# A change to a kernel

A Trainium2 kernel in raw Bass. Each change is traced through the code before it is run; then its result is given, and at the end why.

## The inputs

From the reference program:

~~~python
kernel_name = 'mk_seq_postln_d2_jaxref_r8_462d90'
~~~

The reference program's inputs, by name, type and shape:

~~~text
L0_attn_x: float32 [4, 1024, 128]
L0_attn_gamma: float32 [128]
L0_attn_w_q: float32 [128, 1024]
L0_attn_w_kv: float32 [128, 2048]
L0_attn_null_kv: float32 [16, 4, 64]
L0_attn_q_scale: float32 [64]
L0_attn_k_scale: float32 [64]
L0_attn_w_out: float32 [1024, 128]
L0_ffn_router_w: float32 [8, 128]
L0_ffn_gate_w: float32 [8, 352, 128]
L0_ffn_up_w: float32 [8, 352, 128]
L0_ffn_down_w: float32 [8, 128, 352]
L1_attn_q_weight: float32 [128, 16, 8]
L1_attn_v_weight: float32 [128, 16, 8]
L1_attn_out_w: float32 [128, 128]
L1_attn_out_b: float32 [128]
L1_ffn_gate_w: float32 [128, 16]
L1_ffn_gate_b: float32 [16]
L1_ffn_shared_wg: float32 [128, 64]
L1_ffn_shared_wu: float32 [128, 64]
L1_ffn_shared_wd: float32 [64, 128]
L1_ffn_experts_wg: float32 [16, 128, 64]
L1_ffn_experts_wu: float32 [16, 128, 64]
L1_ffn_experts_wd: float32 [16, 64, 128]
~~~

## The kernel

This version passes the check below. Parts that the changes do not touch are left out, as marked.

~~~python
from contextlib import ExitStack
import numpy as np
import concourse.bass as bass
from concourse import mybir
F32 = mybir.dt.float32
BF16 = mybir.dt.bfloat16
I32 = mybir.dt.int32
U32 = mybir.dt.uint32
ALU = mybir.AluOpType
ACT = mybir.ActivationFunctionType
AX = mybir.AxisListType
P = 128
# ... lines 13 to 16 left out
HG = 4
NG = H // HG
TURNS = NB * NG
KW = HG * DH
NKEY = SEQ + NNULL
NKT = (NKEY + P - 1) // P
# ... lines 23 to 42 left out
TAB = HG * NKT + TT * HG
# ... lines 44 to 46 left out
def constants():
# ... lines 48 to 54 left out
    for g in range(NG):
        h = slice(g * HG, g * HG + HG)
# ... lines 57 to 78 left out
    return {
# ... lines 80 to 83 left out
        "c_gk": bits(gk.reshape(P, NKEY)), "c_edge": bits(edge), "c_selr": bits(selr.reshape(6 * HG, 4, P)),
# ... lines 85 to 87 left out
def build(nc, a, out):
    ctx = ExitStack()
    with ctx:
        def sb(name, shape, dt=F32, scope=ctx):
            return scope.enter_context(nc.sbuf_tensor(name, shape, dt))
# ... lines 93 to 98 left out
        half = sb("half", [P, 2, 64])
# ... lines 100 to 108 left out
        class Norm:
# ... lines 110 to 120 left out
            def vector_stats(self, dve, src, n):
# ... lines 122 to 125 left out
                hold(dve)
# ... lines 127 to 130 left out
                nc.vector.tensor_scalar(self.vareps[:, self.slot(n)], self.mv[:, self.slot(n), :, 1], EPS, None, ALU.add).then_inc(self.var, 1)
            def vector_shift(self, n):
                nc.vector.tensor_scalar(self.minus[:], self.mv[:, 0, :, 0], -1.0, None, ALU.mult).then_inc(self.neg, 1)
            def pool_shift(self, pool, n):
                pool.wait_ge(self.var, n + 1)
                nc.gpsimd.tensor_tensor(self.rstd[:, 0], self.vareps[:, 0], half[:, 0, 0:NB], ALU.pow).then_inc(self.root, 1)
                pool.wait_ge(self.root, n + 1)
                hold(pool)
                pool.wait_ge(self.neg, n - self.since + 1)
                hold(pool)
                nc.gpsimd.tensor_tensor(self.shift[:], self.minus[:], self.rstd[:, 0], ALU.mult).then_inc(self.moved, 1)
# ... lines 142 to 147 left out
            def vector_apply(self, dve, src, dst, n):
                dve.wait_ge(self.root, n + 1)
                for b in range(NB):
                    last = nc.vector.tensor_scalar(dst[:, b, :], src[:, b, :], self.mv[:, self.slot(n), b, 0:1],
                                                   self.rstd[:, self.slot(n), b:b + 1], ALU.subtract, ALU.mult)
# ... lines 153 to 156 left out
            def pool(self, pool, n):
                pool.wait_ge(self.var, n + 1)
                nc.gpsimd.tensor_tensor(self.rstd[:, self.slot(n)], self.vareps[:, self.slot(n)], half[:, 0, 0:NB], ALU.pow).then_inc(self.root, 1)
# ... lines 160 to 168 left out
        with ExitStack() as sc:
            def s1(name):
                spent.append(nc.alloc_semaphore(name))
                return spent[-1]
            wt = sb("wts", [P, 2, 3 * KW], F32, sc)
            wo = sb("wo", [P, 2, 2, D], F32, sc)
            tabs = sb("tabs", [P, NG, TAB], F32, sc)
            GK = sb("GK", [P, NKEY], BF16, sc)
            E = sb("E", [P, TT, 2, 2, DH], BF16, sc)
            selr = sb("selr", [6 * HG, 4, P], BF16, sc)
            nvt = sb("nvt", [NNULL, NG, KW], F32, sc)
            nkT = sb("nkT", [P, 2 * NG, NNULL], F32, sc)
            scl = sb("scl", [P, 3], F32, sc)
            sums = sb("sums", [P, 2, 32], F32, sc)
            ones = sb("ones", [P, 32], F32, sc)
            rows_n = sb("rows_n", [P, 512], F32, sc)
            rows_d = sb("rows_d", [P, 512], F32, sc)
            w1qt = sb("w1qt", [P, D], F32, sc)
            w1v = sb("w1v", [P, D], F32, sc)
            w1m = sb("w1m", [P, D], F32, sc)
            blk = sb("blk", [P, D], F32, sc)
            nks = sb("nks", [H * NNULL, 2, DH], F32, sc)
            nk2 = sb("nk2", [H * NNULL, 2, DH], F32, sc)
            nkss = sb("nkss", [H * NNULL, 2], F32, sc)
            gam = sb("gam", [P, 1], F32, sc)
            xnt = nc.dram_tensor("xnt", (P, NB, TT, P), F32).ap()
            xnst = sb("xnst", [P, 2, NB, P], F32, sc)
            xT = sb("xT", [P, 2, NKEY], F32, sc)
            keyb = sb("keyb", [P, 2, HG * NKT], F32, sc)
            raw = sb("qkraw", [P, 2, 4, 512], F32, sc)
            sq = sb("sq", [P, 4, 512], F32, sc)
# ... lines 200 to 205 stand in the diff
            RT = sb("RT", [6 * HG, SEQ], BF16, sc)
            GQ = sb("GQ", [P, 2, 2, SEQ], BF16, sc)
            QT = sb("QT", [P, 2, 2, SEQ], F32, sc)
            KT = sb("KT", [P, 2, 2, NKEY], F32, sc)
            V = sb("V", [P, 2, NKT, KW], F32, sc)
            Psum = sb("Psum", [P, 2, 2, SEQ], F32, sc)
            Pr = [sb(f"P{i}", [P, 2, NQ[i + 1]], F32, sc) for i in range(4)]
            OT = sb("OT", [P, 2, SEQ], F32, sc)
            rden = sb("rden", [P, 2, 4, 4], F32, sc)
            part = sb("part", [P, 2, 2, 4, D], F32, sc)
            S = [ps(f"S{i}", [P, SEQ], F32, sc) for i in range(2)]
            O = ps("O", [P, SEQ], F32, sc)
            W = [ps(f"W{i}", [P, 512], F32, sc) for i in range(2)]
            ld_x, ld_w, ld_c, ld_f = [s1(f"ld_x{b}") for b in range(NB)], s1("ld_w"), s1("ld_c"), s1("ld_f")
            ld_xw, ld_wo = [s1(f"ld_xw{i}") for i in range(2)], [s1(f"ld_wo{i}") for i in range(2)]
            consts = s1("consts")
            scale_ok, null_ss, null_rn, null_k, null_t, null_te = (
                s1("scale_ok"), s1("null_ss"), s1("null_rn"), s1("null_k"), s1("null_t"), s1("null_te"))
            st_xn, xnt_mm, xnt_ok, ld_rows = [s1(f"st_xn{i}") for i in range(2)], s1("xnt_mm"), s1("xnt_ok"), s1("ld_rows")
            g_mm, g_ok, m_mm, m_ok = s1("g_mm"), s1("g_ok"), s1("m_mm"), s1("m_ok")
            prep_mm, prep_ev = s1("prep_mm"), [s1(f"prep_ev{i}") for i in range(2)]
# ... lines 227 to 232 stand in the diff
            PAST_OUT, PAST_ADD, PAST_SUM = 12, 16, 2
            def probs(p, jt):
                return Psum[:, p] if jt == 0 else Pr[(jt - 1) % 4][:]
            AT = {"P00": "0b", "P01": "0b", "P02": "1b", "P03": "2a", "N0": "3b", "T0": "4b", "V3": "4b", "P10": "5a", "P11": "5b",
                  "P12": "6a", "P13": "6b", "V0": "7a", "V1": "8a", "N1": "8b", "T1": "9b", "V2": "9b", "E0": "10b",
                  "R0": "11a", "S00": "12b", "S01": "12b", "S02": "13b", "S03": "13b", "E1": "14b",
                  "R1": "15a", "S10": "16a", "S11": "16b", "S12": "18a", "S13": "18a"}
            BANK = dict(zip(AT, (0, 1, 1, 0, 0, 0, 1, 1, 0, 1, 0, 1, 0, 1, 0, 1, 1, 0, 0, 1, 0, 1, 1, 0, 1, 0, 0, 1)))
            PREP = tuple(AT)
            PROJ = (("P00", "P01", "P02", "P03"), ("P10", "P11", "P12", "P13"))
            NORMS, TURNED, EDGE, ROOTS = ("N0", "N1"), ("T0", "T1"), ("E0", "E1"), ("R0", "R1")
            VALS = ("V0", "V1", "V2", "V3")
            SPREAD = (("S00", "S01", "S02", "S03"), ("S10", "S11", "S12", "S13"))
            PAIR_BEFORE = {"P03": (1, 1), "N0": (1, 2), "T0": (1, 3), "V3": (1, 3), "R0": (0, 1), "S00": (0, 2), "S01": (0, 2),
                           "S02": (0, 3), "S03": (0, 3)}
            PREP_BEFORE = (("T1", "E0", ("R0", None), ("S00", "S01")), ("P00", "P02", ("P03", None), ("N0", None)))
            def prepared(n, k):
                return len(PREP) * n + PREP.index(k) + 1
            def emptied(n, k):
                same = [j for j in PREP if BANK[j] == BANK[k]]
                return len(same) * n + same.index(k) + 1
            def formed(t, p, j):
                return PAST_OUT + 12 * t + 6 * p + j + 1
# ... lines 256 to 264 stand in the diff
            def bcast(ap, shape):
                return ap.broadcast_to(shape)
            block = sc.enter_context(nc.Block())
            @block.sync
            def _(sp):
                def load_batch(b):
                    sp.dma_start(X[:, :, b, :], a["x"][:, :, b, :]).then_inc(ld_x[b], 16)
                def load_rows(b):
                    sp.dma_start(xT[:, b % 2, NNULL:NKEY].rearrange("p (c n) -> p c n", n=P), xnt[:, b]).then_inc(ld_rows, 16)
                def load_weights(n, r):
                    sp.dma_start(wt[:, r, :], a["w_qkv"][:, bass.ds(n % NG, 1), :].rearrange("p a n -> p (a n)")).then_inc(ld_xw[r], 16)
                def load_out(n, r):
                    sp.dma_start(wo[:, r], a["w_out"][:, bass.ds((n % NG) * 2, 2), :]).then_inc(ld_wo[r], 16)
                def clear(t):
                    sp.dma_start(xg.rearrange("(t p r) d -> p t r d", t=TURNS, p=P)[:, bass.ds(t, 1)].rearrange("p t r d -> p (t r) d"),
                                 zero[:].unsqueeze(1).broadcast_to([P, ZR, D])).then_inc(st_z, 16)
                    sp.dma_start(yg.rearrange("(t p r) d -> p t r d", t=TURNS, p=P)[:, bass.ds(t, 1)].rearrange("p t r d -> p (t r) d"),
                                 zero[:].unsqueeze(1).broadcast_to([P, ZR, D])).then_inc(st_zy, 16)
                load_batch(0)
                sp.dma_start(idf[:], a["c_idf"]).then_inc(ld_f, 16)
                sp.dma_start(gam[:], a["gamma"]).then_inc(ld_f, 16)
                load_weights(0, 0)
                sp.dma_start(scl[:, 0:1], a["q_scale"]).then_inc(ld_c, 16)
                sp.dma_start(scl[:, 1:2], a["k_scale"]).then_inc(ld_c, 16)
                sp.dma_start(sums[:], a["c_pair"]).then_inc(ld_c, 16)
                sp.dma_start(nks[:, 0, :], a["null_k"]).then_inc(ld_c, 16)
                sp.dma_start(nvt[:], a["null_v"]).then_inc(ld_c, 16)
                load_batch(1)
                for dst, src in ((idb, "c_idb"), (tabs, "c_tab"), (selr, "c_selr"), (rank, "c_rank"), (GK, "c_gk"), (E, "c_edge")):
# ... lines 294 to 321 left out
            def _(pe):
                pe.sem_inc(pv, STEPS)
                pe.sem_inc(out_mm, PAST_OUT)
                def free_for_prep(n, k, alone):
                    bank = BANK[k]
# ... lines 327 to 332 left out
                    before = [j for j in PREP[:PREP.index(k)] if BANK[j] == bank]
                    if before:
                        pe.wait_ge(prep_ev[bank], emptied(n, before[-1]))
                    elif not isinstance(n, int) or n:
                        pe.wait_ge(prep_ev[bank], emptied(n - 1, SPREAD[1][2 + bank]))
                def project(n, r, lap, c, j, alone):
# ... lines 339 to 347 left out
                    nc.tensor.matmul(W[BANK[k]][:], wt[:, r, at:at + P], xT[:, n // NG % 2, NNULL + 512 * c:NNULL + 512 * c + 512],
                                     start=True, stop=True).then_inc(prep_mm, 1)
                def norms(n, c, alone):
# ... lines 351 to 353 left out
                    for j in range(4):
                        last = nc.tensor.matmul(W[BANK[k]][32 * j:32 * j + 32, :], sums[:, j % 2, :], sq[:, j, :], start=True, stop=True)
                    last.then_inc(prep_mm, 1)
                def norms_turned(n, c, alone):
                    k = TURNED[c]
                    free_for_prep(n, k, alone)
                    pe.wait_ge(prep_ev[BANK[NORMS[c]]], emptied(n, NORMS[c]))
                    for u in range(4):
                        last = nc.tensor.transpose(W[BANK[k]][:, u * P:(u + 1) * P], rows_n[:, u * P:(u + 1) * P], idf[:])
                    last.then_inc(prep_mm, 1)
                def vals(n, r, j, alone):
                    k = VALS[j]
                    free_for_prep(n, k, alone)
                    for i in range(2):
                        o = W[BANK[k]][:, i * KW:(i + 1) * KW]
# ... lines 369 to 371 left out
                def edges(n, c, alone):
# ... lines 373 to 375 left out
                    w = W[BANK[k]][:].bitcast(BF16).rearrange("p (a n) -> p a n", a=2)
# ... lines 377 to 380 left out
                def roots(n, r, c, alone):
# ... lines 382 to 384 left out
                    w = W[BANK[k]][:].bitcast(BF16)
                    for u in range(4):
                        last = nc.tensor.transpose(w[0:6 * HG, u * P:(u + 1) * P], R[:, 4 * c + u].rearrange("p a b -> p (a b)"), idb[:])
                    if c == 0:
                        last = nc.tensor.matmul(W[BANK[k]][0:NNULL, KW:2 * KW], xT[:, n // NG % 2, SEQ:NKEY], wt[:, r, 2 * KW:], start=True, stop=True)
                    last.then_inc(prep_mm, 1)
                def spread(n, c, j, alone):
                    k = SPREAD[c][j]
                    free_for_prep(n, k, alone)
                    if j == 0:
                        pe.wait_ge(prep_ev[BANK[ROOTS[c]]], emptied(n, ROOTS[c]))
                    nc.tensor.matmul(W[BANK[k]][:], selr[:, j, :], RT[:, 512 * c:512 * c + 512], start=True, stop=True).then_inc(prep_mm, 1)
                def prepare(n, r, lap, at, alone=False):
                    for c in range(2):
                        for j in range(4):
                            if AT[PROJ[c][j]] == at:
                                project(n, r, lap, c, j, alone)
                        if AT[NORMS[c]] == at:
                            norms(n, c, alone)
                        if AT[TURNED[c]] == at:
                            norms_turned(n, c, alone)
                    for j in range(4):
                        if AT[VALS[j]] == at:
                            vals(n, r, j, alone)
                    for c in range(2):
                        if AT[EDGE[c]] == at:
                            edges(n, c, alone)
                        if AT[ROOTS[c]] == at:
                            roots(n, r, c, alone)
                        for j in range(4):
                            if AT[SPREAD[c][j]] == at:
                                spread(n, c, j, alone)
                def scores(t, r, p, jt):
# ... lines 418 to 422 left out
                    if jt == 0:
                        for k in SPREAD[1][2 * p:2 * p + 2]:
                            pe.wait_ge(prep_ev[BANK[k]], emptied(t, k))
                    lag = 2 if jt >= 6 else 1
                    for c in range(0, n, 512):
                        w = min(512, n - c)
                        for hh in range(2):
                            d = slice(hh * DH, (hh + 1) * DH)
                            if c == 0:
                                pe.wait_ge(exp_ok, 2 * STEPS * t + 2 * (STEPS + s - lag) + hh + 1)
                                hold(pe)
# ... lines 434 to 441 left out
                def values(t, r, p, jt):
                    s = p * NKT + jt
                    m = min(P, NKEY - jt * P)
                    if s == 0:
                        pe.wait_ge(prep_ev[BANK["R0"]], emptied(t, "R0"))
                        pe.wait_ge(prep_ev[BANK["V2"]], emptied(t, "V2"))
# ... lines 448 to 451 left out
                    hold(pe)
# ... lines 453 to 460 left out
                def masses(t, p, ahead):
                    pe.wait_ge(add_ok, PAST_ADD + 16 * t + 8 * p + 8)
                    if ahead:
                        pe.wait_ge(prep_ev[0], emptied(t + 1 + p, PREP_BEFORE[p][0]))
# ... lines 465 to 472 left out
                def masses_turned(t, p, ahead):
                    pe.wait_ge(out_ev[0], stored(t, p, 0, 1))
                    if ahead:
                        pe.wait_ge(prep_ev[1], emptied(t + 1 + p, PREP_BEFORE[p][1]))
# ... lines 477 to 483 left out
                def outputs(t, r, lap, p, half_, ahead):
                    if half_ == 0 and p == 0:
                        pe.wait_ge(ld_wo[r], 16 * (lap + 1))
                    for bank in range(2):
                        k = PREP_BEFORE[p][2 + half_][bank]
                        if ahead and k:
                            pe.wait_ge(prep_ev[bank], emptied(t + 1 + p, k))
# ... lines 491 to 493 left out
                    hold(pe)
# ... lines 495 to 543 left out
                for s in range(STEPS + 1):
                    prepare(0, 0, 0, f"{s}a", True)
                    prepare(0, 0, 0, f"{s}b", True)
                    if s == 2:
# ... lines 548 to 556 left out
                        pe.wait_ge(consts, 3)
                    for h in AT_LAPS.get(s, ()):
# ... lines 559 to 567 left out
            def _(act):
                credit(act, ot_ok)
                act.sem_inc(exp_ok, 2 * STEPS)
                def evict(n, c, j):
                    k = PROJ[c][j]
                    act.wait_ge(prep_mm, prepared(n, k))
                    if not isinstance(n, int) or n:
                        act.wait_ge(prep_ev[BANK[SPREAD[c][j]]], emptied(n - 1, SPREAD[c][j]))
                    hold(act)
                    nc.scalar.copy(raw[:, c, j, :], W[BANK[k]][:]).then_inc(prep_ev[BANK[k]], 1)
                def square(n, c, j):
                    k = PROJ[c][j]
                    act.wait_ge(prep_ev[BANK[k]], emptied(n, k))
# ... lines 581 to 584 left out
                    hold(act)
                    nc.scalar.activation(sq[:, j, :], raw[:, c, j, :], ACT.Square).then_inc(sq_ok, 1)
                def edges_out(n, r, c):
                    k = EDGE[c]
                    act.wait_ge(prep_mm, prepared(n, k))
                    nc.scalar.copy(GQ[:, r, :, 512 * c:512 * c + 512],
                                   W[BANK[k]][:].bitcast(BF16).rearrange("p (a n) -> p a n", a=2)).then_inc(prep_ev[BANK[k]], 1)
                def prepare(n, r, s):
                    for c in range(2):
                        for j in range(4):
                            if AT[PROJ[c][j]][:-1] == str(s):
                                evict(n, c, j)
                                square(n, c, j)
                        if AT[EDGE[c]][:-1] == str(s):
                            edges_out(n, r, c)
                def weights(t, r, p, jt):
                    s = p * NKT + jt
                    n, at = NQ[jt], SHALF(jt)
                    m = min(P, NKEY - jt * P)
                    if s == 0:
                        act.wait_ge(tab_ok, t + 1)
                    if jt == 0:
                        act.wait_ge(out_mm, formed(t - 1, p, 0))
                    elif jt <= 4:
                        act.wait_ge(pv, STEPS * t + STEPS + s - 4)
                        act.wait_ge(add_ok, PAST_ADD + 16 * t + 8 * p + jt - 4)
                    else:
                        act.wait_ge(pv, STEPS * t + STEPS + s - 3)
                        act.wait_ge(add_ok, PAST_ADD + 16 * t + 8 * p + jt - 4)
                    for hh in range(2):
                        act.wait_ge(qk, 2 * STEPS * t + 2 * s + hh + 1)
                        hold(act)
                        nc.scalar.activation(probs(p, jt)[0:m, hh, 0:n], S[hh][0:m, at:at + n], ACT.Exp,
                                             bias=keyb[0:m, r, (2 * p + hh) * NKT + jt:(2 * p + hh) * NKT + jt + 1]).then_inc(exp_ok, 1)
                def pair_out(t, p):
                    act.wait_ge(pv, STEPS * t + STEPS + (p + 1) * NKT)
                    act.wait_ge(out_mm, formed(t - 1, p, 5))
                    for k in range(2):
                        hold(act)
                        nc.scalar.copy(OT[:, p, k * 512:(k + 1) * 512], O[:, k * 512:(k + 1) * 512]).then_inc(ot_ok, 1)
                def turn(t, r, ahead):
                    for s in range(STEPS):
                        weights(t, r, s // NKT, s % NKT)
                        if s == 0 and (not isinstance(t, int) or t):
                            pair_out(t - 1, 1)
                        if ahead:
# ... lines 631 to 636 stand in the diff
                        at = NNULL + 512 * (h % 2)
                        to = xT[:, h // 2, at:at + 512].rearrange("p (b n) -> p b n", b=NB)
                    else:
                        to = xnst[:, h % 2]
                        if h >= AHEAD + 2:
# ... lines 642 to 647 stand in the diff
                for s in range(STEPS):
                    prepare(0, 0, s)
                    if s == 2:
                        act.wait_ge(null_t, 1)
# ... lines 652 to 659 stand in the diff
                    turn(2 * i + 2, 0, True)
                turn(TURNS - 1, 1, False)
                pair_out(TURNS - 1, 1)
            @block.vector
            def _(dve):
                credit(dve, *out_ev)
                dve.sem_inc(add_ok, PAST_ADD)
                dve.sem_inc(x_sum, PAST_SUM)
                def rows_out(n, c):
                    k = NORMS[c]
                    dve.wait_ge(prep_mm, prepared(n, k))
                    nc.vector.tensor_copy(rows_n[:], W[BANK[k]][:]).then_inc(prep_ev[BANK[k]], 1)
                def norms_out(n, c):
                    k = TURNED[c]
                    dve.wait_ge(prep_mm, prepared(n, k))
                    if not isinstance(n, int) or n:
                        dve.wait_ge(rn_ok, 8 * n + 4 * c - 4)
                    hold(dve)
                    w = W[BANK[k]][:].rearrange("p (u j x) -> p u j x", u=4, j=4)
# ... lines 679 to 684 stand in the diff
                    nc.vector.tensor_copy(V[:, r, 2 * j:2 * j + 2, :].rearrange("p a n -> p (a n)"), W[BANK[k]][:]).then_inc(prep_ev[BANK[k]], 1)
                def parts(n, c):
                    dve.wait_ge(rn_ok, 8 * n + 4 * c + 4)
                    if not isinstance(n, int) or n:
                        dve.wait_ge(prep_mm, prepared(n - 1, ROOTS[c]))
                    hold(dve)
                    at = 4 * c
                    ga = HG * NKT + at * HG
                    rk, ek = 10 * n + 5 * c, 14 * n + 7 * c
                    heads = lambda x: x.rearrange("p u (a b) -> p u a b", a=2)
                    nc.vector.tensor_tensor(heads(ee[:, 0]), rn[:, c, :, 0:2 * HG].rearrange("p u (j h) -> p u j h", j=4)[:, :, 0:4:2],
                                            heads(rn[:, c, :, 2 * HG:]), ALU.mult).then_inc(e_ok, 1)
                    own = rn[:, c, :, 0:2 * HG]
                    nc.vector.tensor_copy(R[:, at:at + 4, :, 0], own).then_inc(r_ok, 1)
                    dve.wait_ge(e_ok, ek + 1)
                    nc.vector.tensor_tensor(ee[:, 1].rearrange("p u h -> p (u h)"),
                                            tabs[:, bass.ds(n % NG, 1), ga:ga + 4 * HG].rearrange("p a n -> p (a n)"),
                                            ee[:, 0].rearrange("p u h -> p (u h)"), ALU.subtract).then_inc(e_ok, 1)
                    for k in range(2):
                        dve.wait_ge(r_ok, rk + 2 * k + 1)
                        hold(dve)
                        nc.vector.tensor_tensor(rres[:, k], own if k == 0 else rres[:, 0], R[:, at:at + 4, :, k], ALU.subtract).then_inc(r_ok, 1)
                        dve.wait_ge(e_ok, ek + 2 * k + 2)
                        hold(dve)
                        nc.vector.tensor_copy(E[:, at:at + 4, :, :, k], heads(ee[:, k + 1])).then_inc(e_ok, 1)
                        dve.wait_ge(r_ok, rk + 2 * k + 2)
                        hold(dve)
                        nc.vector.tensor_copy(R[:, at:at + 4, :, k + 1], rres[:, k]).then_inc(r_ok, 1)
                        dve.wait_ge(e_ok, ek + 2 * k + 3)
                        hold(dve)
                        nc.vector.tensor_tensor(heads(ee[:, k + 2]), heads(ee[:, k + 1]), E[:, at:at + 4, :, :, k], ALU.subtract).then_inc(e_ok, 1)
                    dve.wait_ge(e_ok, ek + 6)
                    hold(dve)
                    nc.vector.tensor_copy(E[:, at:at + 4, :, :, 2], heads(ee[:, 3])).then_inc(e_ok, 1)
                def roots_out(n, r, c):
                    k = ROOTS[c]
                    dve.wait_ge(prep_mm, prepared(n, k))
                    if c == 0:
                        nc.vector.tensor_copy(V[0:NNULL, r, NKT - 1, :], W[BANK[k]][0:NNULL, KW:2 * KW])
                    nc.vector.tensor_copy(RT[:, 512 * c:512 * c + 512], W[BANK[k]][0:6 * HG, 0:256].bitcast(BF16)).then_inc(prep_ev[BANK[k]], 1)
                def scale(n, r, c, j):
                    k = SPREAD[c][j]
                    dve.wait_ge(prep_mm, prepared(n, k))
                    dve.wait_ge(prep_ev[BANK[PROJ[c][j]]], emptied(n, PROJ[c][j]))
                    hold(dve)
                    if j % 2 == 0:
                        nc.vector.scalar_tensor_tensor(QT[:, r, j // 2, 512 * c:512 * c + 512], raw[:, c, j, :], scl[:, 2:3], W[BANK[k]][:],
                                                       ALU.mult, ALU.mult).then_inc(prep_ev[BANK[k]], 1)
                    else:
                        at = NNULL + 512 * c
                        nc.vector.tensor_tensor(KT[:, r, j // 2, at:at + 512], raw[:, c, j, :], W[BANK[k]][:],
                                                ALU.mult).then_inc(prep_ev[BANK[k]], 1)
                def prepare(n, r, at):
                    for c in range(2):
                        if AT[NORMS[c]] == at:
# ... lines 740 to 746 stand in the diff
                            vals_out(n, r, j)
                    for c in range(2):
                        if AT[ROOTS[c]] == at:
                            roots_out(n, r, c)
# ... lines 751 to 757 stand in the diff
                    s = p * NKT + jt
                    dve.wait_ge(cut, STEPS * t + s + 1)
                    if jt == 1:
                        dve.wait_ge(pv, STEPS * t + STEPS + s)
                    else:
                        dve.wait_ge(add_ok, PAST_ADD + 16 * t + 8 * p + jt - 1)
                    hold(dve)
                    x = Psum[0:m, p, :, Q0[jt]:SEQ]
                    nc.vector.tensor_tensor(x, x, probs(p, jt)[0:m, :, 0:NQ[jt]], ALU.add).then_inc(add_ok, 1)
                def masses_out(t, p):
                    dve.wait_ge(out_mm, formed(t, p, 0))
                    hold(dve)
                    nc.vector.tensor_copy(rows_d[:], W[0][:]).then_inc(out_ev[0], 1)
                def shares_out(t, p):
                    dve.wait_ge(out_mm, formed(t, p, 1))
                    hold(dve)
                    nc.vector.reciprocal(rden[:, p], W[1][:].rearrange("p (u j x) -> p u j x", u=4, j=4)[:, :, :, 0]).then_inc(out_ev[1], 1)
                def outputs_out(t, p, half_):
                    for hh in range(2):
                        dve.wait_ge(out_mm, formed(t, p, 2 + 2 * half_ + hh))
                        if hh == 0:
                            dve.wait_ge(out_ev[1], stored(t, p, 1, 1))
                            dve.wait_ge(x_sum, PAST_SUM + 4 * t + 2 * p + half_ - 1)
                        hold(dve)
                        nc.vector.tensor_tensor(part[:, half_, hh], W[hh][:].rearrange("p (u d) -> p u d", u=4),
                                                rden[:, p, :, 2 * half_ + hh].unsqueeze(2).broadcast_to([P, 4, D]),
                                                ALU.mult).then_inc(out_ev[hh], 1)
                def gather(t, p, half_):
# ... lines 786 to 788 left out
                    hold(dve)
                    nc.vector.tensor_tensor(part[:, half_, 0], part[:, half_, 0], part[:, half_, 1], ALU.add).then_inc(summed, 1)
                    dve.wait_ge(summed, 4 * t + 2 * p + half_ + 1)
                    hold(dve)
                    x = X[:, 4 * half_:4 * half_ + 4, bass.ds(b, 1), :].rearrange("p u a d -> p (u a) d")
                    nc.vector.tensor_tensor(x, x, part[:, half_, 0], ALU.add).then_inc(x_sum, 1)
                def turn(t, r, ahead):
                    past = not isinstance(t, int) or t
                    for s in range(STEPS):
                        if s == 0 and past:
                            prepare(t, r, "18a")
                            add(t - 1, 1, NKT - 1)
# ... lines 801 to 815 left out
                        if s and (s - 1) % NKT and s not in late:
                            add(t, (s - 1) // NKT, (s - 1) % NKT)
# ... lines 818 to 823 left out
                        for k in late.get(s, ()):
                            add(t, k // NKT, k % NKT)
                def finish(t):
                    add(t, 1, NKT - 1)
# ... lines 828 to 835 left out
                nc.vector.memset(half[:, 0, :], -0.5)
                nc.vector.memset(half[:, 1, :], 0.5).then_inc(consts, 1)
                nc.vector.memset(ones[:], 1.0)
                nc.vector.memset(xT[:, :, 0:NNULL], 0.0).then_inc(consts, 1)
# ... lines 840 to 846 left out
                nc.vector.scalar_tensor_tensor(scl[:, 2:3], scl[:, 0:1], ATT_SCALE, scl[:, 1:2], ALU.mult, ALU.mult).then_inc(scale_ok, 1)
                dve.wait_ge(scale_ok, 1)
                nc.vector.tensor_scalar(sums[:, 0, 2:4], sums[:, 0, 0:2], scl[:, 2:3], scl[:, 2:3], ALU.mult, ALU.mult).then_inc(consts, 1)
                nc.vector.tensor_tensor(nks[:, 1, :], nks[:, 0, :], nks[:, 0, :], ALU.mult).then_inc(null_ss, 1)
                dve.wait_ge(null_ss, 1)
                nc.vector.tensor_reduce(nkss[:, 0:1], nks[:, 1, :], AX.X, ALU.add).then_inc(null_ss, 1)
# ... lines 853 to 855 left out
                nc.vector.tensor_scalar(nk2[:], nks[:, 0, :].unsqueeze(1).broadcast_to([H * NNULL, 2, DH]), nkss[:, 1:2], None,
                                        ALU.mult).then_inc(null_k, 1)
# ... lines 858 to 862 left out
                nc.vector.tensor_tensor(w1m[:], S[0][:, 0:D], blk[:], ALU.mult).then_inc(g_ok, 1)
                dve.wait_ge(m_mm, 1)
                nc.vector.tensor_copy(w1q[:, 1, :], S[1][:, 0:D]).then_inc(m_ok, 1)
                for s in range(STEPS + 1):
                    prepare(0, 0, f"{s}a")
                    prepare(0, 0, f"{s}b")
                    for h in DVE_LAPS.get(s, ()):
                        dve.wait_ge(xnt_mm, h - 1)
                        hold(dve)
                        first.vector_apply(dve, half_of(h), xns0[h % 2], h)
                turn(0, 0, True)
                for i in range(TURNS // 2 - 1):
                    turn(2 * i + 1, 1, True)
                    turn(2 * i + 2, 0, True)
                turn(TURNS - 1, 1, False)
                finish(TURNS - 1)
            @block.gpsimd
            def _(pool):
                def tables(n, r):
                    pool.wait_ge(exp_ok, 2 * STEPS * n)
                    hold(pool)
                    nc.gpsimd.tensor_copy(keyb[:, r], tabs[:, bass.ds(n % NG, 1), 0:HG * NKT].rearrange("p a n -> p (a n)")).then_inc(tab_ok, 1)
                    nc.gpsimd.tensor_copy(KT[:, r, :, 0:NNULL], nkT[:, bass.ds((n % NG) * 2, 2), :]).then_inc(nk_ok, 1)
                def root(n, c, u):
                    if u == 0:
                        pool.wait_ge(prep_ev[BANK[TURNED[c]]], emptied(n, TURNED[c]))
                        if not isinstance(n, int) or n:
                            pool.wait_ge(r_ok, 10 * n + 5 * c - 5)
                            pool.wait_ge(e_ok, 14 * n + 7 * c - 7)
                        hold(pool)
# ... lines 893 to 899 stand in the diff
                def null_values(n):
                    pool.wait_ge(prep_ev[BANK["V0"]], emptied(n, "V0"))
                    nc.gpsimd.tensor_copy(V[0:NNULL, n % 2, 0, :], nvt[:, n % NG, :]).then_inc(nv_ok, 1)
                def cut_future(t, p, jt):
                    s = p * NKT + jt
                    m = min(P, NKEY - jt * P)
                    w = min(P - (NNULL if jt == 0 else 0), NQ[jt])
                    pool.wait_ge(exp_ok, 2 * STEPS * t + 2 * STEPS + 2 * s + 2)
                    hold(pool)
                    own = probs(p, jt)[0:m, :, 0:w]
                    nc.gpsimd.affine_select(own, own, [[0, 2], [1, w]], ALU.is_ge, 0.0, base=NNULL if jt == 0 else 0,
                                            channel_multiplier=-1).then_inc(cut, 1)
                def turn(t, r, ahead):
                    past = not isinstance(t, int) or t
                    if ahead:
                        tables(t + 1, 1 - r)
                    for s in range(STEPS):
                        cut_future(t, s // NKT, s % NKT)
                        if ahead:
                            prepare(t + 1, s)
                pool.wait_ge(consts, 1)
                for h in range(2):
                    first.pool(pool, h)
                pool.wait_ge(null_ss, 3)
                nc.gpsimd.tensor_tensor(nkss[:, 1:2], nkss[:, 0:1], half[0:H * NNULL, 0, 0:1], ALU.pow).then_inc(null_rn, 1)
                for h in range(2, TT):
                    first.pool(pool, h)
                pool.wait_ge(ld_c, LDC)
                pool.wait_ge(null_te, 2)
                nc.gpsimd.tensor_copy(keyb[:, 0], tabs[:, 0, 0:HG * NKT]).then_inc(tab_ok, 1)
# ... lines 930 to 953 left out
        def first_of(dve, vals, top, eq, key, mkey, hot, s, n, rk, w):
# ... lines 955 to 959 left out
            nc.vector.tensor_tensor(key, eq, rk, ALU.mult).then_inc(s, 1)
# ... lines 961 to 964 left out
        with ExitStack() as sc:
# ... lines 966 to 988 left out
            which = sb("which", [P, 3, NBLK], F32, sc)
# ... lines 990 to 1160 left out
            def _(dve):
# ... lines 1162 to 1167 left out
                def place_of(c):
                    dve.wait_ge(rk_mm, c + 1)
                    dve.wait_ge(hold_ok, c + 1)
                    nc.vector.tensor_tensor(spot[:, 0], RK[c % 2][:, 0:NB * E0].rearrange("p (b e) -> p b e", b=NB),
                                            held[:].unsqueeze(1).broadcast_to([P, NB, E0]), ALU.add).then_inc(rk_ok, 1)
                    dve.wait_ge(rk_ok, c + 1)
                    nc.vector.tensor_tensor(spot[:, 1], spot[:, 0], hot0[:, c % 2], ALU.mult).then_inc(spot_ok, 1)
                    nc.vector.tensor_tensor(held[:], held[:], TOT[c % 2][:, 0:E0], ALU.add).then_inc(hold_ok, 1)
                    dve.wait_ge(spot_ok, c + 1)
                    with nc.allow_low_precision("row numbers"):
                        nc.vector.tensor_reduce(place[:, c, :], spot[:, 1], AX.X, ALU.add).then_inc(dst_ok, 1)
# ... lines 1179 to 1197 left out
                nc.vector.tensor_reduce(blocks_of[:], over[:], AX.X, ALU.add).then_inc(cnt, 1)
                dve.wait_ge(cnt, 3)
                nc.vector.tensor_tensor(cums[:], blocks_of[:].unsqueeze(1).broadcast_to([P, E0, E0]), below, ALU.mult).then_inc(cnt, 1)
                dve.wait_ge(cnt, 4)
                nc.vector.tensor_reduce(cum[:], cums[:], AX.X, ALU.add).then_inc(cnt, 1)
# ... lines 1203 to 1206 left out
                nc.vector.tensor_tensor(past[:, 1], past[:, 0], blocks_of[:].unsqueeze(1).broadcast_to([P, NBLK, E0]), ALU.mult)
                nc.vector.tensor_reduce(which[:, 0, :], past[:, 0], AX.X, ALU.add).then_inc(cnt, 1)
                dve.wait_ge(cnt, 7)
                nc.vector.tensor_reduce(which[:, 1, :], past[:, 1], AX.X, ALU.add)
                nc.vector.scalar_tensor_tensor(which[:, 2, :], which[:, 0, :], float(FULL // P), jays, ALU.mult, ALU.add).then_inc(cnt, 1)
# ... lines 1212 to 1216 left out
                def step(s, ph, lap):
                    if real(s + 1):
# ... lines 1219 to 1222 left out
                        nc.vector.tensor_tensor(hid[:, k, :], sg[:, k, :], U[k][:, 0:I0], ALU.mult).then_inc(hid_ok, 1)
# ... lines 1224 to 1242 left out
        with ExitStack() as sc:
# ... lines 1244 to 1434 left out
            def _(act):
# ... lines 1436 to 1453 left out
                def exponentials(c):
# ... lines 1455 to 1458 left out
                    for t in range(NB - 1):
                        n = NB - 1 - t
                        w = dist[:, at:at + n, :]
                        nc.scalar.activation(wf[:, t, t + 1:NB, :], w, ACT.Exp, scale=-(DH1 ** -0.5))
                        last = nc.scalar.activation(wf[:, t + 1:NB, t, :], w, ACT.Exp, scale=-(DH1 ** -0.5))
# ... lines 1464 to 1475 left out
                def sigmoids(c):
                    act.wait_ge(lg_ok, c + 1)
                    wait_some(act, ex1_ok, c)
                    nc.scalar.activation(sc1[:, 1], sc1[:, 0], ACT.Exp, scale=-1.0).then_inc(ex_ok, 1)
# ... lines 1480 to 1522 left out
            def _(dve):
                def arrive(c):
                    dve.wait_ge(ld_y[c % 2], 64 * (c // 2 + 1))
                    nc.vector.tensor_tensor(X[:, c], X[:, c], yin[:, c % 2], ALU.add).then_inc(x_ok, 1)
# ... lines 1527 to 1531 left out
                def own_rows(c):
                    dve.wait_ge(norm.done, n2(c) + 1)
                    wait_some(dve, yb_ok, c)
                    nc.vector.tensor_tensor(y1[:], x2[:], ob1[:].unsqueeze(1).broadcast_to([P, NB, D]),
                                            ALU.add).then_inc(yb_pre, 1)
# ... lines 1537 to 1546 left out
                def distances(c):
                    dve.wait_ge(sqd_ok, c + 1)
                    wait_some(dve, wf_ok, c)
                    nc.vector.tensor_reduce(dist[:], sqd[:].rearrange("p a (h d) -> p (a h) d", d=DH1), AX.X,
                                            ALU.add).then_inc(dist_ok, 1)
                def shares(c):
                    dve.wait_ge(wf_ok, c + 1)
                    nc.vector.tensor_reduce(den[:, 0, :], wf[:].rearrange("p t s h -> p t h s"), AX.X,
                                            ALU.add).then_inc(den_ok, 1)
                    dve.wait_ge(den_ok, c + 1)
                    nc.vector.reciprocal(den[:, 1, :], den[:, 0, :]).then_inc(rden_ok, 1)
                    dve.wait_ge(rden_ok, c + 1)
                    nc.vector.tensor_tensor(wn[:], wf[:], den[:, 1, :].rearrange("p (t h) -> p t h", t=NB).unsqueeze(2)
                                            .broadcast_to([P, NB, NB, H1]), ALU.mult).then_inc(wn_ok, 1)
                def weigh(c, g):
# ... lines 1562 to 1565 left out
                    nc.vector.tensor_tensor(prod[:].rearrange("p t s (h d) -> p t (s h) d", d=DH1),
                                            qv[:, 1].rearrange("p s (h d) -> p (s h) d", d=DH1).unsqueeze(1).broadcast_to(shape),
                                            wn[:, 2 * g:2 * g + 2].rearrange("p t s h -> p t (s h)").unsqueeze(3).broadcast_to(shape),
                                            ALU.mult).then_inc(pr_ok, 1)
                    dve.wait_ge(pr_ok, n + 1)
                    nc.vector.tensor_tensor(prod[:, :, 0:2], prod[:, :, 0:2], prod[:, :, 2:4], ALU.add).then_inc(half_ok, 1)
                    dve.wait_ge(half_ok, n + 1)
                    wait_some(dve, o_mm, c)
                    nc.vector.tensor_tensor(o1[:, 2 * g:2 * g + 2], prod[:, :, 0], prod[:, :, 1], ALU.add).then_inc(o1_ok, 1)
                def joined(c):
# ... lines 1576 to 1578 left out
                    nc.vector.tensor_tensor(y2[:], Y1, y1[:], ALU.add).then_inc(yb_ok, 1)
# ... lines 1580 to 1582 left out
                def logits(c):
                    dve.wait_ge(r_mm, c + 1)
                    wait_some(dve, ex_ok, c)
                    nc.vector.tensor_tensor(sc1[:, 0], R, gb1[:].unsqueeze(1).broadcast_to([P, NB, E1]),
                                            ALU.add).then_inc(lg_ok, 1)
                def pick_one(c):
                    dve.wait_ge(ex_ok, c + 1)
                    nc.vector.tensor_scalar(sc1[:, 2], sc1[:, 1], 1.0, None, ALU.add).then_inc(ex1_ok, 1)
                    dve.wait_ge(ex1_ok, c + 1)
                    nc.vector.reciprocal(sc1[:, 3], sc1[:, 2]).then_inc(sig_ok, 1)
                    dve.wait_ge(sig_ok, c + 1)
                    first_of(dve, sc1[:, 3], top[:, 0, :], eq[:], key[:], top[:, 1, :], hot[:, 0], pick1, c, rk, E1)
                def pick_other(c):
                    dve.wait_ge(pick1, 5 * c + 5)
                    nc.vector.scalar_tensor_tensor(rest[:], hot[:, 0], -4.0, sc1[:, 3], ALU.mult, ALU.add).then_inc(rest_ok, 1)
                    dve.wait_ge(rest_ok, c + 1)
                    first_of(dve, rest[:], top[:, 2, :], eq[:], key[:], top[:, 3, :], hot[:, 1], pick2, c, rk, E1)
                def weights(c):
                    dve.wait_ge(pick2, 5 * c + 5)
                    nc.vector.tensor_tensor(top[:, 4, :], top[:, 0, :], top[:, 2, :], ALU.add)
                    nc.vector.tensor_tensor(hot[:, 0], hot[:, 0], hot[:, 1], ALU.add).then_inc(num_ok, 1)
                    dve.wait_ge(num_ok, c + 1)
                    nc.vector.reciprocal(top[:, 5, :], top[:, 4, :])
                    nc.vector.tensor_tensor(rest[:], hot[:, 0], sc1[:, 3], ALU.mult).then_inc(rd_ok, 1)
                    dve.wait_ge(rd_ok, c + 1)
                    nc.vector.tensor_tensor(wt[:, 0, :, 0:E1], rest[:],
                                            top[:, 5, :].unsqueeze(2).broadcast_to([P, NB, E1]), ALU.mult).then_inc(w_ok, 1)
# ... lines 1610 to 1617 left out
                def gated(c, j):
                    n, k = ROWS[j], NJ1 * c + j
                    dve.wait_ge(silu5, k + 1)
                    nc.vector.tensor_tensor(raw[0:n, k % 2, :], sg[0:n, k % 2, :], U[k % 2][0:n, :],
                                            ALU.mult).then_inc(prod_ok, 1)
                def shared(c, j):
# ... lines 1624 to 1627 left out
                    nc.vector.tensor_tensor(hid[0:n, k % 3, :], raw[0:n, k % 2, :], M[0:n, :],
                                            ALU.mult).then_inc(hid5_ok, 1)
                def ended(c):
# ... lines 1631 to 1634 left out
                    nc.vector.scalar_tensor_tensor(xs[:], X[:, c], 2.0, T5, ALU.mult, ALU.add).then_inc(x5_ok, 1)
# ... lines 1636 to 1698 left out
def credit(engine, *signals):
    for signal in signals:
        engine.sem_inc(signal, CREDIT)
def hold(engine):
    engine.nop(nofuse=True)
def layout(x):
# ... lines 1705 to 1711 left out
        for k, (at, rows) in enumerate(KB0):
# ... lines 1713 to 1722 left out
    return {
# ... lines 1724 to 1727 left out
        "null_v": f(nkv[:, :, 1].reshape(NG, HG, NNULL, DH).transpose(2, 0, 1, 3).reshape(NNULL, NG, KW)),
# ... lines 1729 to 1753 left out
~~~

## The check

Each version is built for the chip and then run in the instruction-level simulator with its race detector on. The run must end, and the outputs must be finite and agree with the reference within bounds. A version can fail by a data race, a semaphore race, a deadlock, NaN or inf, wrong values, a read of memory that it has not written, or a refusal by the build. The simulator fills memory that was never written with NaN and refuses most reads of bytes that still belong to an earlier tile.

## Change 1, to the kernel above

~~~diff
--- before.py
+++ after.py
@@ -200,6 +200,7 @@
             nm = sb("nm", [P, 2, 4, 3 * HG], F32, sc)
             rn = sb("rn", [P, 2, 4, 3 * HG], F32, sc)
             powers = half[:].rearrange("p a n -> p (a n)")[:, 64 - 2 * HG:64 + HG]
+            flat = sb("flat", [P, 4, 4 * 3 * HG], F32, sc)
             rres = sb("rres", [P, 2, 4, 2 * HG], F32, sc)
             ee = sb("ee", [P, 4, 4, HG], F32, sc)
             R = sb("R", [P, TT, 2 * HG, 3], BF16, sc)
@@ -227,6 +228,7 @@
             out_mm, out_ev = s1("out_mm"), [s1(f"out_ev{i}") for i in range(2)]
             sq_ok, bd_ok, rn_ok, r_ok, e_ok = s1("sq_ok"), s1("bd_ok"), s1("rn_ok"), s1("r_ok"), s1("e_ok")
             tab_ok, nk_ok, nv_ok = s1("tab_ok"), s1("nk_ok"), s1("nv_ok")
+            flat_ok, step_ok, warm = s1("flat_ok"), s1("step_ok"), s1("warm")
             qk, exp_ok, cut, pv, add_ok, ot_ok = s1("qk"), s1("exp_ok"), s1("cut"), s1("pv"), s1("add_ok"), s1("ot_ok")
             summed, x_sum = s1("summed"), s1("x_sum")
             STEPS = 2 * NKT
@@ -256,9 +258,9 @@
             def stored(t, p, bank, j):
                 return CREDIT + 6 * t + 3 * p + j
             AHEAD = 4
-            AT_LAPS = {6: (2, 3), 9: (4, 5), 13: (6, 7)}
-            DVE_LAPS = {4: (2, 3), 9: (4, 5), 13: (6, 7)}
-            ACT_LAPS = {7: (2, 3), 10: (4, 5), 14: (6, 7)}
+            AT_LAPS = {6: (2, 3), 8: (4, 5), 9: (6, 7)}
+            DVE_LAPS = {4: (2, 3), 6: (4, 5), 8: (6, 7)}
+            ACT_LAPS = {7: (2, 3), 8: (4, 5), 10: (6, 7)}
             def half_of(h):
                 return X[:, 4 * (h % 2):4 * (h % 2) + 4, h // 2, :]
             xns0 = [xn[:], Psum[:, 1, 0, 0:CH].rearrange("p (b d) -> p b d", b=NB)]
@@ -631,6 +633,12 @@
                             prepare(t + 1, 1 - r, s)
                         if s == NKT:
                             pair_out(t, 0)
+                def first_roots(c):
+                    act.wait_ge(prep_ev[BANK[TURNED[c]]], emptied(0, TURNED[c]))
+                    if c:
+                        act.wait_ge(step_ok, 7)
+                    hold(act)
+                    nc.scalar.activation(flat[:, 0], nm[:, c].rearrange("p u n -> p (u n)"), ACT.Sqrt).then_inc(flat_ok, 1)
                 def settled(h):
                     act.wait_ge(xnt_mm, h + 1)
                     if h < AHEAD:
@@ -642,6 +650,8 @@
                             act.wait_ge(st_xn[h % 2], 16 * ((h - AHEAD) // 2))
                     nc.scalar.activation(to, S[h % 2][:, 0:CH].rearrange("p (b n) -> p b n", b=NB), ACT.Copy,
                                          scale=gam[:, 0:1]).then_inc(xnt_ok, 1)
+                act.wait_ge(consts, 1)
+                nc.scalar.activation(keyb[:, 1, 0:1], half[:, 1, 0:1], ACT.Sqrt).then_inc(warm, 1)
                 act.wait_ge(ld_f, 32)
                 settled(0)
                 settled(1)
@@ -652,8 +662,13 @@
                         src = O[:, 0:H * NNULL].rearrange("p (g h k) -> p g h k", g=2 * NG, h=2)
                         for hh in range(2):
                             nc.scalar.copy(nkT[hh * DH:(hh + 1) * DH], src[hh * DH:(hh + 1) * DH, :, hh, :]).then_inc(null_te, 1)
+                    for c in range(2):
+                        if AT[TURNED[c]][:-1] == str(s):
+                            first_roots(c)
                     for h in ACT_LAPS.get(s, ()):
                         settled(h)
+                act.wait_ge(warm, 1)
+                nc.scalar.activation(keyb[:, 1, 0:1], half[:, 1, 0:1], ACT.Exp).then_inc(warm, 1)
                 turn(0, 0, True)
                 for i in range(TURNS // 2 - 1):
                     turn(2 * i + 1, 1, True)
@@ -679,6 +694,28 @@
                     nc.vector.tensor_copy(nm[:, c, :, 2 * HG:].rearrange("p u (a b) -> p u a b", a=2), w[:, :, 0:4:2, 2:4])
                     nc.vector.tensor_scalar(nm[:, c, :, 0:2 * HG].rearrange("p u (j h) -> p u j h", j=4), w[:, :, :, 0:2], 1e-24, None,
                                             ALU.max).then_inc(prep_ev[BANK[k]], 1)
+                def first_roots(c):
+                    y, a_, b_ = flat[:, 1], flat[:, 2], flat[:, 3]
+                    v, out = nm[:, c].rearrange("p u n -> p (u n)"), rn[:, c].rearrange("p u n -> p (u n)")
+                    k = 7 * c
+                    dve.wait_ge(flat_ok, c + 1)
+                    nc.vector.tensor_scalar(b_, flat[:, 0], 1e-15, None, ALU.max).then_inc(step_ok, 1)
+                    dve.wait_ge(step_ok, k + 1)
+                    nc.vector.reciprocal(y, b_).then_inc(step_ok, 1)
+                    dve.wait_ge(step_ok, k + 2)
+                    hold(dve)
+                    nc.vector.tensor_tensor(a_, y, v, ALU.mult).then_inc(step_ok, 1)
+                    dve.wait_ge(step_ok, k + 3)
+                    nc.vector.tensor_tensor(b_, a_, y, ALU.mult).then_inc(step_ok, 1)
+                    dve.wait_ge(step_ok, k + 4)
+                    nc.vector.tensor_scalar(a_, b_, -0.5, 1.5, ALU.mult, ALU.add).then_inc(step_ok, 1)
+                    dve.wait_ge(step_ok, k + 5)
+                    nc.vector.tensor_tensor(out, y, a_, ALU.mult).then_inc(step_ok, 1)
+                    dve.wait_ge(step_ok, k + 6)
+                    nc.vector.tensor_tensor(rn[:, c, :, 2 * HG:], rn[:, c, :, 2 * HG:], nm[:, c, :, 2 * HG:],
+                                            ALU.mult).then_inc(step_ok, 1)
+                    dve.wait_ge(step_ok, k + 7)
+                    dve.sem_inc(rn_ok, 4)
                 def vals_out(n, r, j):
                     k = VALS[j]
                     dve.wait_ge(prep_mm, prepared(n, k))
@@ -740,7 +777,9 @@
                             rows_out(n, c)
                         if AT[TURNED[c]] == at:
                             norms_out(n, c)
-                    if at == "9b":
+                            if n == 0:
+                                first_roots(c)
+                    if at == ("9b" if n else "5b"):
                         parts(n, 0)
                     for j in range(4):
                         if AT[VALS[j]] == at:
@@ -751,7 +790,7 @@
                         for j in range(4):
                             if AT[SPREAD[c][j]] == at:
                                 scale(n, r, c, j)
-                    if at == "12b":
+                    if at == ("12b" if n else "10a"):
                         parts(n, 1)
                 def add(t, p, jt):
                     m = min(P, NKEY - jt * P)
@@ -893,7 +932,7 @@
                     nc.gpsimd.tensor_tensor(rn[:, c, u], nm[:, c, u], powers, ALU.pow).then_inc(rn_ok, 1)
                 def prepare(n, s):
                     for c, u, at in ((0, 0, 4), (0, 1, 5), (0, 2, 6), (0, 3, 7), (1, 0, 8), (1, 1, 9), (1, 2, 9), (1, 3, 10)):
-                        if s == at:
+                        if s == at and n:
                             root(n, c, u)
                     if s == 11:
                         null_values(n)
~~~

### Trace

**Step 1. The diff, hunk by hunk.**
- SBUF: `flat` [P, 4, 48] F32, 768 bytes per partition.
- Semaphores: `flat_ok`, `step_ok`, `warm`.
- `AT_LAPS`, `DVE_LAPS`, `ACT_LAPS`: halves 4 to 7 move earlier. They touch `S[0]`, `S[1]`, `xns0`, `xnst`, `xnt_mm`, `xnt_ok`.
- ScalarE `first_roots(c)`: Sqrt of `nm[:, c]` into `flat[:, 0]`.
- ScalarE: a Sqrt into `keyb[:, 1, 0:1]` before the prologue and an Exp into the same column after it, both on `warm`.
- ScalarE prologue loop: calls `first_roots` at steps 4 and 9.
- VectorE `first_roots(c)`: seven operations on `flat`, `nm`, `rn`, then `dve.sem_inc(rn_ok, 4)`.
- VectorE `prepare`: for n = 0, calls `first_roots` after `norms_out`, and moves `parts(0, 0)` to "5b" and `parts(0, 1)` to "10a".
- GpSimd `prepare`: skips `root` for n = 0.

**Step 2. Shapes and arithmetic of the new roots.** With HG = 4, `nm[:, c]` is [P, 4, 12], which flattens to 48, matching `flat[:, k]`. `powers` covers eight -0.5 values and four 0.5 values, so the old result was rsqrt in columns 0 to 7 and sqrt in 8 to 11. The new chain clamps the root at 1e-15, takes the reciprocal y, forms y(1.5 - 0.5vy²), and multiplies the last four columns by v. Does a zero in the unclamped columns make a NaN? With v = 0, y = 1e15, both products are 0, `out` = 1.5e15, and the final product is 0. The clamped columns have v of at least 1e-24, so their roots are at least 1e-12. All values stay finite and all operands are SBUF float32.

**Step 3. Ordering inside the root chain.** For c = 0 ScalarE waits `prep_ev[BANK[TURNED[c]]]`, raised by the last writer of `nm`. VectorE waits `flat_ok` 1, then `step_ok` 1 to 7. For c = 1 ScalarE rewrites `flat[:, 0]` only after `step_ok` 7, and VectorE counts 8 to 14. `a_` and `b_` are reused only behind the preceding count. The in-place multiply on `rn` follows count 6 or 13. This chain has a wait for each dependency.

**Step 4. `rn_ok` now has two producers.** VectorE raises it to 4 and then 8 for n = 0. GpSimd's n = 1 increments start in `root(1, 0, 0)`, which waits for `norms_out(1, 0)` through `prep_ev`. VectorE issues that after both prologue `sem_inc`s. Values 4 and 8 therefore come from VectorE, and 9 to 16 from GpSimd. The skipped `root(0, ...)` waits are replaced by `parts` waiting on `rn_ok` 4 and 8. GpSimd's later writes of `rn` still wait `r_ok` 5 and `e_ok` 7 for n = 1, c = 0, matching five and seven increments per `parts`.

**Step 5. Did `parts` lose a load guarantee?** The old `rn_ok` came from GpSimd after `pool.wait_ge(ld_c, LDC)`, which covered `tabs` and `E`. VectorE itself reads `scl` and `nks`, loaded on `ld_c`, before its prologue. Its wait lies in omitted lines, so the exact count cannot be shown. No fault is established here.

**Step 6. Can the earlier laps deadlock?**
- VectorE step 4 at "4b" waits `flat_ok` 1, supplied by ScalarE step 4 once `norms_out(0, 0)` has incremented `prep_ev`. Only then does `vals_out` for V3 release bank 1 to P10.
- VectorE step 4 laps 2, 3 feed TensorE step 6. VectorE step 6 laps 4, 5 wait `xnt_mm` 3, 4 from there.
- ScalarE step 7 settles 2, 3. TensorE step 8 does 4, 5, and ScalarE step 8 settles them.
- VectorE step 8 laps 6, 7 wait `xnt_mm` 5, 6. TensorE step 9 transposes 6, 7.
- ScalarE step 9 runs `first_roots(1)` after T1, and step 10 settles 6, 7 with `st_xn` 16.

Each printed wait points to an earlier or equal step without a cycle. TensorE's own lap waits and the stores' issuer are omitted.

**Step 7. First warm write.** `act.wait_ge(consts, 1)` precedes the read of `half[:, 1]`, and the memset of 0.5 raises that count. The write to `keyb[:, 1, 0:1]` precedes `null_te` on ScalarE, and GpSimd waits `null_te` 2 before any printed `keyb` copy. This write is early and has a path to GpSimd.

**Step 8. Second warm write: who else writes `keyb[:, 1]`?** After all 18 prologue steps ScalarE runs `nc.scalar.activation(keyb[:, 1, 0:1], half[:, 1, 0:1], ACT.Exp).then_inc(warm, 1)`. GpSimd's `turn(0, 0, True)` begins with `tables(1, 1)`, which copies all of `keyb[:, 1]`.

Does `pool.wait_ge(exp_ok, 2 * STEPS * n)` order them? For n = 1 the threshold is 36. ScalarE starts with `act.sem_inc(exp_ok, 2 * STEPS)`, which is 36. The wait is already met at kernel start and says nothing about the warm Exp.

The first real `exp_ok` increments come from `weights(0, ...)`, giving 37 and 38. GpSimd waits for 38 in `cut_future(0, 0, 0)`, which follows `tables(1, 1)`. Nothing printed on GpSimd waits on `warm`.

**Step 9. Is there an order the other way?** ScalarE's wait before the Exp is `warm` 1, its own first activation. Its `tab_ok` wait comes later, in `weights(0, ...)`, and only for 1, which the prologue copy of `keyb[:, 0]` supplies. `tables(1, 1)` raises `tab_ok` to 2, awaited only at turn 1. So neither write is ordered before the other.

GpSimd's known prologue waits, such as `null_values(0)` on V0 near step 7, end well before ScalarE's step 17. With the n = 0 roots gone, GpSimd arrives sooner still. The likely order is table copy first, then Exp, leaving exp(0.5), about 1.65, as head 0's bias for key tile 0 in turn 1. GpSimd lines 930 to 953 are omitted, but every printed signal after the Exp is an `exp_ok` above 36, which GpSimd first needs after the copy. The Trainium skill states that engines run in parallel and synchronise only through semaphores.

**Step 10. Weighing.** The root chain, the `rn_ok` handover and the laps hold as far as printed. The unordered pair on `keyb[:, 1, 0]`, ScalarE's Exp against GpSimd's `tables(1, 1)` copy, exists whatever the timing. It would also spoil turn 1's bias, but the race should be met before outputs are compared. The forecast is a data race.

Verdict before the run: it fails with a data race (chance of passing: 10 in 100).

### Result

The version failed with a data race.

~~~text
RaceCondition: Single-core race (core 0)
WRITE(keyb) without proper synchronization with prior op WRITE(keyb) which is Pool instruction #18, but this WRITE is only synchronized with Pool instructions through #14.
Prior Instruction I-15705 :  PL TensorCopy out=[dt.float32@keyb_set+36:[[72, 128], [1, 36]]] in=[dt.float32@tabs_set+68:[[272, 128], [1, 36]]]  update:S[tab_ok]++1
Current Instruction I-7758 : ACT Activation wait:S[warm]>=1 out=[dt.float32@keyb_set+36:[[72, 128], [1, 1]]] in=[dt.float32@half_set+64:[[128, 128], [1, 1]], 0, 1, 0] func=ActivationFunctionType.Exp  update:S[warm]++1
~~~

## Trying a fix

Step 8 found this fault. Pool #18 is the TensorCopy of `tables(1, 1)` into `keyb[:, 1]`, and I-7758, the Exp with `warm` >= 1, is ordered only after Pool #14. The Exp needs another destination: `flat[:, 0]` is dead once `step_ok` reaches 8.

~~~diff
--- before.py
+++ after.py
@@ -668,6 +668,6 @@
                     for h in ACT_LAPS.get(s, ()):
                         settled(h)
-                act.wait_ge(warm, 1)
-                nc.scalar.activation(keyb[:, 1, 0:1], half[:, 1, 0:1], ACT.Exp).then_inc(warm, 1)
+                act.wait_ge(step_ok, 8)
+                nc.scalar.activation(flat[:, 0, 0:1], half[:, 1, 0:1], ACT.Exp).then_inc(warm, 1)
                 turn(0, 0, True)
                 for i in range(TURNS // 2 - 1):
~~~

The Exp no longer touches `keyb`. Count 8 follows the last VectorE read of `flat[:, 0]`, which itself follows the second Sqrt, so both earlier accesses are ordered. VectorE reaches 8 without needing this Exp, and no space is added. The early Sqrt stays ordered through `null_te`. The remaining risk is a fault hidden in later turns or in the numerics of the new roots. Chance of passing: 82 in 100.

The patched version passed the check.

The run confirms that the Exp no longer conflicts with `keyb`; it was made in the simulator, and the patched version was not run on a chip. The patch cures the fault and keeps both warming activations. The ScalarE wait for VectorE's clamp at count 8 states the order that reusing `flat` needs. The early Sqrt still writes `keyb[:, 1, 0:1]`; the printed `null_te` path orders it before the copy.

## Why change 1 failed

A borrowed column needs an order against its owner's write, and a count met by initial credit gives none. The wait in `tables` also stands in the passing kernel, where it keeps GpSimd from overwriting bias that ScalarE's exponentials still read. No printed ScalarE line there writes `keyb`, so the credit is safe.

A chip could be harmed: the Trainium skill's architecture page says engines run in parallel and synchronize only through semaphores. An Exp landing after the copy leaves about 1.65 where turn 1 reads its bias (not run). The opposite order would be harmless.

The trace in hindsight. The forecast was right, and by the right cause. Steps 8 and 9 decided it, and the race message bears out the order that step 9 called likely, for that simulated run.

Step 9 is false in "every printed signal after the Exp is an `exp_ok` above 36": the Exp raises `warm`, and turn 0 also raises `prep_ev`, `sq_ok` and `ot_ok`. GpSimd's printed waits on turn 0's `prep_ev` follow the copy, so the finding stands.

Step 4 is false in "are replaced by `parts` waiting on `rn_ok` 4 and 8": those waits are unchanged; the skipped `prep_ev` wait moved to ScalarE's `first_roots`.

Steps 5, 6 and 9 leaned on left-out lines. For the simulator, the pass of the patched version settles the doubts of steps 5 and 6, and the race message settles that of step 9.

To carry over. When a dummy activation is added to warm a table, its scratch destination is written like any other: find every access to those bytes, by its own engine too, and the wait or drain that orders it before or after the dummy write. A wait that an initial semaphore credit already meets gives no order against work issued after the credit.
